# A change to a kernel

A Trainium2 kernel in raw Bass. Each change is traced through the code before it is run; then its result is given, and at the end why.

## The inputs

From the reference program:

~~~python
kernel_name = 'mk_seq_postln_d1_jaxref_r8_41af75'
~~~

The reference program's inputs, by name, type and shape:

~~~text
L0_attn_hidden_states: float32 [8, 512, 128]
L0_attn_W_in: float32 [512, 128]
L0_attn_conv_w: float32 [256, 4]
L0_attn_conv_b: float32 [256]
L0_attn_log_dt: float32 [256]
L0_attn_log_A_real: float32 [256, 8]
L0_attn_A_imag: float32 [256, 8]
L0_attn_C_re: float32 [256, 8]
L0_attn_C_im: float32 [256, 8]
L0_attn_D: float32 [256]
L0_attn_W_out: float32 [128, 256]
L0_ffn_gate_w: float32 [8, 128]
L0_ffn_gate_b: float32 [8]
L0_ffn_expert_bias: float32 [8]
L0_ffn_w1: float32 [8, 128, 512]
L0_ffn_b1: float32 [8, 512]
L0_ffn_w2: float32 [8, 512, 128]
L0_ffn_b2: float32 [8, 128]
~~~

## The kernel

This version passes the check below. Parts that the changes do not touch are left out, as marked.

~~~python
import math
from contextlib import ExitStack
import numpy as np
import concourse.bass as bass
from concourse import mybir
F32 = mybir.dt.float32
I32 = mybir.dt.int32
U32 = mybir.dt.uint32
ALU = mybir.AluOpType
ACT = mybir.ActivationFunctionType
AX = mybir.AxisListType
P = 128
BATCH, SEQ, DM = 8, 512, 128
CHAN, STATES, TAPS = 256, 8, 4
EXPERTS, DFF = 8, 512
TOKENS = BATCH * SEQ
CHUNK = P
CHUNKS = SEQ // CHUNK
TILES = TOKENS // P
PAIRS = TILES // 2
GH = 8
STRIPS, STRIP = 4, 32
PAIR = GH // STRIPS
GROUPS = CHAN // GH
LAGS = CHUNKS - 1
SCOLS = LAGS * BATCH
KLEN = CHUNK + 1
KROW = 2 * CHUNK
BLOCKS = TILES + EXPERTS - 1
REGION = TOKENS + P
EMPTY_ROW = EXPERTS // 2 * REGION
SLOT_ROWS = EMPTY_ROW + P
FILL_ROWS = 7
FILL_TURNS = SLOT_ROWS // P // FILL_ROWS
FILLS = (5, 5, 5, 4)
KINDS = EXPERTS + 1
MANY = 1000.0
EARLY_QUADS = 5
EARLY_BLOCKS = 12
assert EARLY_BLOCKS <= 4 * EARLY_QUADS - (EXPERTS - 1) and EARLY_BLOCKS % 4 == 0
QUADS = TILES // 4
ROW = DM + 4
TOKEN_COL = DM
NO_TOKEN = 1 << 17
FCH = DFF // P
EPS = 1e-5
MAGIC = float(1.5 * 2 ** 23)
TWO_PI = 6.2831850
QUARTER = float(math.pi / 2)
TURN = float(1.0 / (2.0 * math.pi))
T_SLOTS = 8
LAG_ORDER = (3, 1, 2)
X_BANKS, Z_BANKS = (4, 5, 0, 1), (2, 3, 6, 7)
LEAD = 3
A_BATCH = 4
XPAD = TAPS - 1
FIRST = 2 * GH
EARLY = 14
UP_BANKS, SLOT_BANKS, DOWN_BANKS = (0, 1, 4, 5), (2, 3), (6, 7)
AHEAD = 2
HT_LEAD, F1_LEAD = 3, 2
ROWS_RING, OUT_RING, STAGE_RING, DEEP = 12, 8, 4, 4
X1_RING = 8
assert EARLY_BLOCKS == ROWS_RING and BLOCKS == 3 * ROWS_RING + 3
def wait_past(engine, semaphore, count):
    if not isinstance(count, int) or count > 0:
        engine.wait_ge(semaphore, count)
def wait_apart(engine, semaphore, count):
    if not isinstance(count, int) or count > 0:
        engine.wait_ge(semaphore, count)
        engine.nop(nofuse=True)
def build(nc, hidden_t, w_in_t, conv_w, conv_b, states, d_skip, w_out, gate_w_t,
          gate_b, expert_bias, w1, b1, w2, b2, out):
    kext = nc.dram_tensor("kernel_rows", [CHAN, KROW], F32).ap()
    rows_dram = nc.dram_tensor("decay_and_turns", [2, P * GROUPS], F32).ap()
    toeplitz = bass.AP(kext.tensor, 0, [[1, P], [KROW, CHAN], [1, CHUNK]])
    slots_dram = nc.dram_tensor("dispatched_rows", [SLOT_ROWS, ROW], F32).ap()
    out_rows = out.rearrange("b l d -> (b l) d")
    ctx = ExitStack()
    with ctx:
        def sb(name, shape, dt=F32):
            return ctx.enter_context(nc.sbuf_tensor(name, shape, dt))
        def sem(name):
            return ctx.enter_context(nc.semaphore(name))
        banks = ctx.enter_context(nc.psum_tensor("banks", [P, 8 * 512], F32))
        bank = [banks[:, i * 512:(i + 1) * 512] for i in range(8)]
        def backwards(i, at, count):
            return bass.AP(banks[:, :].tensor, i * 512 + at, [[8 * 512, P], [CHUNK, count], [-1, CHUNK]])
        X = sb("X", [P, CHAN, TILES])
        Z = sb("Z", [P, CHAN, TILES])
        BR = sb("BR", [P, 3 * 4096])
        CR = sb("CR", [P, GROUPS * KLEN])
        TR = sb("TR", [P, T_SLOTS * GH * CHUNK])
        RE = sb("RE", [P, 4096 + 3840])
        RW, EN = RE[:, 0:4096], RE[:, 4096:]
# ... lines 96 to 104 left out
        XT = sb("XT", [P, A_BATCH, XPAD + SEQ])
# ... lines 106 to 108 left out
        BC = Wx[:, :, :].rearrange("p t c -> p (t c)").rearrange("p (k m c) -> p k m c", k=2, m=4)
        V = Win[:, 0:2 * GH * SCOLS].rearrange("p (k h c) -> p k h c", k=2, h=GH)
# ... lines 111 to 119 left out
        phase = sb("phase", [P, 1])
# ... lines 121 to 126 left out
        LATE = 2048 + 384
        before = Win[:, 2 * GH * SCOLS:]
# ... lines 129 to 134 left out
        XG = EN[:, 2816:3328].rearrange("p (k h t) -> p k h t", k=2, h=GH)
        YT = EN[:, 3328:3840].rearrange("p (k c) -> p k c", k=2)
        GT = RW[:, 0:2048].rearrange("p (s k c) -> p s k c", s=2, k=4)
# ... lines 138 to 145 left out
        LG = EN[:, 3712:3744].rearrange("p (k e) -> p k e", k=4)
        first = EN[:, 3744:3776].rearrange("p (k e) -> p k e", k=4)
        top = EN[:, 3776:3784].rearrange("p (i k) -> p i k", i=2)
        def late(at, shape, dt=F32):
            view = CR[:, LATE + 768 + at:LATE + 768 + at + shape]
            return view if dt == F32 else view.bitcast(dt)
# ... lines 152 to 154 left out
        free_row = EN[:, 2184:2192]
        brow = EN[:, 2200:2200 + BLOCKS + 1]
        row_steps = EN[:, 2240:2240 + (BLOCKS + 1) * KINDS].rearrange("p (b e) -> p b e", e=KINDS)
        back = EN[:, 2608:2608 + KINDS]
        base = EN[:, 2624:2624 + KINDS]
        bexpf = late(136, BLOCKS + 1)
        bexp = late(176, BLOCKS + 1, I32)
        cnt = late(400, 6 * KINDS).rearrange("p (i e) -> p i e", e=KINDS)
        erow = EN[:, 2192:2200]
        bstart = late(264, BLOCKS + 1)
        first_row = late(304, BLOCKS + 1, I32)
        OH = EN[:, 0:80].rearrange("p (s e k) -> p s e k", s=2, e=EXPERTS)
        upto = EN[:, 80:160].rearrange("p (s c) -> p s c", s=2)
        carry = EN[:, 192:232]
        full_from = EN[:, 232:248].rearrange("p (i e) -> p i e", i=2)
# ... lines 170 to 176 left out
        XS = rows_home[:, 0:ROWS_RING * ROW].rearrange("p (s c) -> p s c", s=ROWS_RING)
        F = rows_home[:, 2048:2048 + OUT_RING * DM].rearrange("p (s c) -> p s c", s=OUT_RING)
        stage_home = Z[:, :, :].rearrange("p t c -> p (t c)")
        WS = stage_home[:, 0:STAGE_RING * DFF].rearrange("p (s c) -> p s c", s=STAGE_RING)
        HT = stage_home[:, 2048:2048 + DEEP * DFF].rearrange("p (s c) -> p s c", s=DEEP)
# ... lines 182 to 264 left out
        s_pl = sem("places_step")
# ... lines 266 to 269 left out
        s_be2 = sem("block_experts_ready")
        s_first = sem("block_rows_ready")
# ... lines 272 to 292 left out
        LOG_DT, LOG_A, A_IM, C_RE, C_IM = range(5)
        (DT, EA, AR, AI, TURNS, TH, EM1, ER, CM1, WR, WI, T1, T2, PP, QQ, AXX, AYY, MX, RAT, PHI, AMP, DEN, T3,
         T4) = range(24)
        def block_of(step, behind):
            n = step - behind
            return n if 0 <= n < BLOCKS else None
        def table_values(engine, which, n, last):
            return nc.values_load_multi_w_load_instructions(
                which[0:1, n:n + 4] if isinstance(n, int) else which[0:1, bass.ds(n, 4)], engines=[engine.engine], min_val=0, max_val=last,
                skip_runtime_bounds_check_because="the table is counted on the chip and clamped to its range")[1]
        def projected(slot, k):
            at = (k % 2) * (DM + EXPERTS)
            return bank[2 + slot * 2 + k // 2][:, at:at + DM + EXPERTS]
        def all_projected(slot, first_col, cols):
            pair = banks[:, (2 + slot * 2) * 512:(4 + slot * 2) * 512].rearrange("p (b c) -> p b c", b=2)
            return pair[:, :, 0:2 * (DM + EXPERTS)].rearrange("p b (k c) -> p b k c", k=2)[:, :, :, first_col:first_col + cols]
        def quad_of(step, behind):
            n = step - behind
            if not 0 <= n < QUADS:
                return None
            return n, n % 2, (n + A_BATCH) % BATCH
        def stage_weights(queue, n, e):
            wait_past(queue, s_up, n - (STAGE_RING - 1))
            queue.dma_start(WS[:, n % STAGE_RING, :], w1.rearrange("e d f -> (e d) f")[bass.ds(e * P, P), :])\
                 .then_inc(s_ws[n % STAGE_RING], 16)
        def load_batch(queue, b):
            slot = b % A_BATCH
            queue.dma_start(XT[:, slot, XPAD:], hidden_t[:, b, :]).then_inc(s_xt[slot], 16)
        block = ctx.enter_context(nc.Block(no_gpsimd_drain=True))
        @block.sync
        def _(sp):
# ... lines 324 to 353 left out
            sp.wait_ge(s_kd, 16)
            sp.wait_ge(s_fill, 16 * len(FILLS))
            def load_toeplitz(r, k):
                group = r * T_SLOTS + k
                if not isinstance(r, int):
                    sp.wait_ge(s_tm, group - (T_SLOTS - 1))
                sp.dma_start(Tring[:, k, :, :], toeplitz[:, bass.ds(group * GH, GH), :]).then_inc(s_t[k], 16)
# ... lines 361 to 375 left out
            def load_slots(n, row):
                slot, turn = n % ROWS_RING, n // ROWS_RING
                if turn:
                    old = n - ROWS_RING
                    sp.wait_ge(s_out[old % OUT_RING], (old // OUT_RING + 1) * 16)
                sp.dma_start(XS[:, slot, :], slots_dram[bass.ds(row, P), :]).then_inc(s_xs[slot], 16)
            sp.wait_ge(s_be2, 1)
            experts = table_values(sp, bexp, 0, EXPERTS - 1)
            for n in range(STAGE_RING):
                stage_weights(sp, n, experts[n])
            sp.wait_ge(s_first, 1)
            rows = table_values(sp, first_row, 0, last_row)
            sp.wait_ge(s_tp, QUADS * 4)
            for n in range(EARLY_QUADS):
                sp.wait_ge(s_sc[(n + A_BATCH) % BATCH], 64)
            for n in range(4):
                load_slots(n, rows[n])
            for g in range(4, BLOCKS, 4):
                if g == EARLY_BLOCKS:
                    sp.wait_ge(s_be2, 2)
                    sp.wait_ge(s_first, 2)
                    for n in range(EARLY_QUADS, QUADS):
                        sp.wait_ge(s_sc[(n + A_BATCH) % BATCH], 64)
                rows = table_values(sp, first_row, g, last_row)
                experts = table_values(sp, bexp, g, EXPERTS - 1)
                for k in range(min(4, BLOCKS - g)):
                    load_slots(g + k, rows[k])
                    stage_weights(sp, g + k, experts[k])
            for k in range(OUT_RING):
                sp.wait_ge(s_out[k], 16 * ((BLOCKS - 1 - k) // OUT_RING + 1))
        @block.gpsimd
        def _(pool):
# ... lines 408 to 433 left out
            def group_tables(r, k):
                g = r * 2 + k
                wait_apart(pool, s_s, g - 1)
                one = bass.ds(g, 1)
                falls = decay.rearrange("p m (s n g) -> p (m s) n g", s=STRIPS, g=GROUPS)[:, :, :, one].rearrange("p m n g -> p m (n g)")
                nc.gpsimd.tensor_tensor(
                    BC[:, k, 0:LAGS, :].rearrange("p m (s r n) -> p (m s) r n", s=STRIPS, r=2),
                    Btab[:, :, :, :, :, one].rearrange("p m s r n g -> p (m s) r (n g)"),
                    falls.unsqueeze(2).to_broadcast([P, LAGS * STRIPS, 2, PAIR * STATES]), ALU.mult).then_inc(s_bc, 1)
# ... lines 443 to 445 left out
            def up_or_down(view, first_up, step_up, first_down, step_down):
                pairs = view.rearrange("p (q r) -> p r q", r=2)
                for r, at, step in ((0, first_up, step_up), (1, first_down, step_down)):
                    nc.gpsimd.iota(pairs[:, r, :], [[step, EXPERTS // 2]], base=at, channel_multiplier=0,
                                   allow_small_or_imprecise_dtypes=True)
# ... lines 451 to 470 left out
            def dispatch(s):
                at = quad_of(s, 0)
                if at:
                    n, slot, batch = at
                    wait_apart(pool, s_pos, n + 1)
                    wait_apart(pool, s_x1, n + 1)
                    if n == 0:
                        pool.wait_ge(s_rconst, 1)
                    for k in range(4):
                        pool.indirect_dma_start(slots_dram, bass.IndirectOffsetOnAxis(pos[:, batch, k:k + 1], 0),
                                                X1[:, batch, k, :], None).then_inc(s_sc[batch], 16)
# ... lines 482 to 513 left out
        def _(act):
# ... lines 515 to 524 left out
            def c_decay(groups):
                for g in groups:
                    last = nc.scalar.activation(Ctab[:, g, :], jrow[:, :], ACT.Exp, scale=sm[:, AR, g:g + 1])
                last.then_inc(s_ce, 1)
# ... lines 529 to 533 left out
            def keep_z(i, k):
                n = i * 4 + k
                if n == PAIRS - 1:
                    act.wait_ge(s_zlast, 1)
                else:
                    act.wait_ge(s_a, n + 1)
                nc.scalar.activation(z_pairs[:, :, k % 2, :, bass.ds(i * 2 + k // 2, 1)].rearrange("p c j b -> p j (c b)"),
                                     bank[Z_BANKS[k]][:, :].rearrange("p (j c) -> p j c", j=2), ACT.Copy).then_inc(s_z, 1)
            def state_sines(i):
                for q, scale, bias in ((1, TWO_PI, 0.0), (0, -TWO_PI, quarter[:, :])):
                    rows = Btab[:, LAG_ORDER[i] - 1, :, q, :, :].rearrange("p s n g -> p s (n g)")
                    act.wait_ge(s_bt, i * 2 + 2)
                    nc.scalar.activation(rows, rows, ACT.Sin, scale=scale, bias=bias).then_inc(s_bs, 1)
            def state_decay(lag):
                nc.scalar.activation(decay[:, lag, :], decay_row, ACT.Exp, scale=tau[:, lag:lag + 1]).then_inc(s_be, 1)
            def c_sines(half):
                part = turnsC[:, half * 16:half * 16 + 16, :].rearrange("p g j -> p (g j)")
                act.wait_ge(s_ct, half + 1)
                nc.scalar.activation(part, part, ACT.Sin, scale=TWO_PI).then_inc(s_cs, 1)
            def c_turns(half):
                act.wait_ge(s_phi, 1)
                for g in range(half * 16, half * 16 + 16):
                    last = nc.scalar.activation(turnsC[:, g, :], jrow[:, :], ACT.Identity, scale=sm[:, TURNS, g:g + 1],
                                                bias=sm[:, PHI, g:g + 1])
                last.then_inc(s_cl, 1)
# ... lines 559 to 589 left out
            def group_input(r, k):
                g = r * 2 + k
                wait_past(act, s_s, g - 1)
                nc.scalar.activation(XG[:, k, :, :], X[:, bass.ds(g * GH, GH), :], ACT.Silu).then_inc(s_xg, 1)
            def group_product(r, k):
                g = r * 2 + k
                wait_past(act, s_y, g)
                nc.scalar.activation(BC[:, k, LAGS, :], Ctab[:, bass.ds(g, 1), 1:KLEN].rearrange("p g j -> p (g j)"),
                                     ACT.Copy).then_inc(s_cc, 1)
                act.wait_ge(s_tm, g + 1)
                later_first = backwards(k, CHUNK - 1, 2)
                nc.scalar.activation(YT[:, k, :].rearrange("p (j u) -> p j u", j=2), later_first, ACT.Copy).then_inc(s_yt, 1)
# ... lines 602 to 608 left out
            def gate_silu(r):
                part = Z[:, bass.ds(r * 2 * GH, 2 * GH), :].rearrange("p c t -> p (c t)")
                nc.scalar.activation(part, part, ACT.Silu).then_inc(s_zs, 1)
            def groups_and_gate(r):
                for k in range(2):
                    group_product(r, k)
                    group_input(r + 1, k)
                gate_silu(r + 1)
# ... lines 617 to 622 left out
            def copy_gated(s):
                at = quad_of(s, 0)
                if at:
                    n, slot, batch = at
                    wait_past(act, s_o, n * 4 - 4)
                    for j in range(2 if n else 1):
                        act.wait_ge(s_tp, n * 4 + (j * 2 + 2))
                        nc.scalar.activation(GT[:, slot, j * 2:j * 2 + 2, :].rearrange("p k c -> p (k c)"), bank[j],
                                             ACT.Copy).then_inc(s_gt, 1)
            def squares(s):
                at = quad_of(s, 1)
                if at:
                    n, slot, batch = at
                    wait_past(act, s_rs, n - 1)
                    for k in range(4):
                        act.wait_ge(s_o, n * 4 + (k // 2 * 2 + 2))
                        wait_past(act, s_sq, n * 4 + k)
                        nc.scalar.activation(square, projected(slot, k)[:, 0:DM], ACT.Square,
                                             accum_out=ssq[:, slot, k:k + 1]).then_inc(s_sq, 1)
            def deviation(s):
                at = quad_of(s, 1)
                if at:
                    n, slot, batch = at
                    act.wait_ge(s_sq, n * 4 + 4)
                    act.wait_ge(s_sqrt, 1)
                    nc.scalar.activation(sd[:, slot, :], ssq[:, slot, :], ACT.Sqrt, scale=1.0 / DM, bias=epscol[:, :])\
                      .then_inc(s_sd, 1)
# ... lines 650 to 657 left out
            def copy_slots(t, j):
                n = t * DEEP + j
                act.wait_ge(s_ep, n + 1)
                wait_past(act, s_up, n - (DEEP - 1))
                nc.scalar.activation(XsT[:, j % DEEP, :], bank[SLOT_BANKS[j % 2]][:, 0:P], ACT.Copy).then_inc(s_ext, 1)
            def expert_deviations(t, j, part):
                act.wait_ge(s_f4, t * DEEP + (j + 1))
                nc.scalar.activation(esd[:, part], emv[:, part, 1], ACT.Sqrt, bias=epscol[:, :]).then_inc(s_f5, 1)
            def bias_and_relu(t, j, experts):
                n = t * DEEP + j
                act.wait_ge(s_up, n + 1)
                wait_past(act, s_dn, n - (DEEP - 1))
                for c in range(FCH):
                    last = nc.scalar.activation(HT[:, j, c * P:c * P + P], bank[UP_BANKS[j]][:, c * P:c * P + P],
                                                ACT.Relu, bias=B1[:, bass.ds(experts[j] * FCH + c, 1)])
                last.then_inc(s_ht, 1)
            def hidden_turn(t, blocks, deviations):
                experts = table_values(act, bexp, t * DEEP, EXPERTS - 1)
                for j in range(DEEP):
                    if j < blocks - 1 or blocks == DEEP:
                        copy_slots(t, j + 1)
                    if j % 2 and deviations:
                        expert_deviations(t, j - DEEP, slice(j - 1, j + 1))
                    if j < blocks:
                        bias_and_relu(t, j, experts)
            act.wait_ge(s_be2, 1)
            nc.scalar.activation(HT[:, 0, 0:1], epscol[:, :], ACT.Copy).then_inc(s_ht, HT_LEAD)
            act.wait_ge(s_ht, HT_LEAD)
            act.wait_ge(s_b1, 16)
            copy_slots(0, 0)
            hidden_turn(0, DEEP, False)
            hidden_turn(1, DEEP, True)
            act.wait_ge(s_be2, 3)
            turns = BLOCKS // DEEP
            with act.Fori(2, turns) as t:
                hidden_turn(t, DEEP, True)
            hidden_turn(turns, BLOCKS - turns * DEEP, True)
            expert_deviations(turns, 1, slice(0, 2))
            expert_deviations(turns, 2, slice(2, 3))
        @block.vector
        def _(dve):
            steps = [0]
            def done(instruction):
                steps[0] += 1
                instruction.then_inc(s_vstep, 1)
                dve.wait_ge(s_vstep, steps[0])
# ... lines 704 to 706 left out
            v = lambda i: sm[:, i, :]
            nc.vector.memset(one_row[:, :], 1.0).then_inc(s_one, 1)
            nc.vector.memset(rs[:, 0, :], 1.0).then_inc(s_v, LEAD)
            nc.vector.memset(rs[:, 1, :], 1.0).then_inc(s_yc, LEAD)
            dve.wait_ge(s_exp1, 1)
            dve.wait_ge(s_params, 16)
            done(stt(v(AR), v(DT), -1.0, v(EA), ALU.mult, ALU.mult))
            done(stt(v(AI), v(DT), TURN, prm[:, A_IM, :], ALU.mult, ALU.mult))
            nc.vector.tensor_copy(v(TURNS), v(AI)).then_inc(s_dec, 2)
            done(ts(smt[:, 1, :], v(AI), 0.5, None, ALU.mult))
            done(nc.vector.tensor_copy(smt[:, 0, :], v(AI)))
            done(ts(sm[:, T1:T1 + 2, :], smt[:, :, :], MAGIC, MAGIC, ALU.add, ALU.subtract))
            tt(smt[:, :, :], smt[:, :, :], sm[:, T1:T1 + 2, :], ALU.subtract).then_inc(s_ang, 1)
            dve.wait_ge(s_win, 16)
            dve.wait_ge(s_cwb, 2)
# ... lines 722 to 724 left out
            def bias(i, k):
                n = i * 4 + k
                dve.wait_ge(s_a, n + 1)
                b = bass.ds(i * 2 + k // 2, 1)
                tt(x_pairs[:, :, k % 2, :, b].rearrange("p c j b -> p j (c b)"),
                   bank[X_BANKS[k]][:, :].rearrange("p (j c) -> p j c", j=2),
                   cbias[:, :].unsqueeze(1).to_broadcast([P, 2, CHAN]), ALU.add).then_inc(s_xb, 1)
            def state_turns(i, step):
                lag = tau[:, LAG_ORDER[i] - 1:LAG_ORDER[i]]
                for half in range(2):
# ... lines 735 to 739 left out
                    if step == 0:
                        ts(cosine, row, lag, MAGIC, ALU.mult, ALU.add).then_inc(s_bw, 1)
                    elif step == 1:
                        ts(cosine, cosine, MAGIC, None, ALU.subtract).then_inc(s_bw, 1)
                    elif step == 2:
                        stt(sine, row, lag, cosine, ALU.mult, ALU.subtract).then_inc(s_bw, 1)
                    else:
                        stt(cosine, sine, -1.0, sine, ALU.mult, ALU.max).then_inc(s_bt, 1)
            dve.wait_ge(s_cb, 16)
            dve.wait_ge(s_const, 1)
# ... lines 750 to 792 left out
            def reflect(condition, about):
                done(ts(v(T2), v(PHI), -2.0, about, ALU.mult, ALU.add))
                done(tt(v(T2), v(T2), v(T1), ALU.mult))
                done(tt(v(PHI), v(PHI), v(T2), ALU.add))
# ... lines 797 to 810 left out
            def c_fraction(half):
                dve.wait_ge(s_cl, half + 1)
                wait_past(dve, s_ct, half)
                part, whole = turnsC[:, half * 16:half * 16 + 16, :], wholeC
                done(ts(whole, part, MAGIC, MAGIC, ALU.add, ALU.subtract))
                tt(part, part, whole, ALU.subtract).then_inc(s_ct, 1)
            def c_table(half):
                part = slice(half * 16, half * 16 + 16)
                dve.wait_ge(s_ce, 2)
                dve.wait_ge(s_cs, half + 1)
                tt(Ctab[:, part, :], Ctab[:, part, :], turnsC[:, part, :], ALU.mult).then_inc(s_c, 1)
# ... lines 822 to 866 left out
            def states(r, k):
                g = r * 2 + k
                dve.wait_ge(s_s, g + 1)
                wait_past(dve, s_y, g)
                shape = [P, STRIPS, PAIR, SCOLS]
                stt(V[:, k, :, :].rearrange("p (s h) c -> p s h c", s=STRIPS),
                    bank[6 + k][:, 0:PAIR * SCOLS].rearrange("p (h c) -> p h c", h=PAIR).unsqueeze(1).to_broadcast(shape),
                    sm[:, AMP, bass.ds(g, 1)],
                    mask8[:, :].rearrange("p (s h) -> p s h", s=STRIPS).unsqueeze(3).to_broadcast(shape), ALU.mult, ALU.mult)\
                    .then_inc(s_v, 1)
            def output(r, k):
                g = r * 2 + k
                group = X[:, bass.ds(g * GH, GH), :].rearrange("p h t -> p (h t)")
                gates = Z[:, bass.ds(g * GH, GH), :].rearrange("p h t -> p (h t)")
                dve.wait_ge(s_zs, r + 1)
                dve.wait_ge(s_y, g + 2)
                tt(group, bank[4 + k][:, 0:GH * TILES], gates, ALU.mult).then_inc(s_yc, 1)
# ... lines 884 to 896 left out
            dve.wait_ge(s_gwp, 1)
            nc.vector.tensor_copy(centre[:, DM:], bank[2][:, 0:EXPERTS]).then_inc(s_gw, 1)
            output(GROUPS // 2 - 1, 1)
            dve.wait_ge(s_wop, 1)
            nc.vector.tensor_copy(Wo.rearrange("p j c -> p (j c)"), bank[3][:, 0:2 * (DM + EXPERTS)])\
              .then_inc(s_wox, 1)
            def scale(s):
                at = quad_of(s, 1)
                if at:
                    n, slot, batch = at
                    dve.wait_ge(s_sd, n + 1)
                    nc.vector.reciprocal(rs[:, slot, :], sd[:, slot, :]).then_inc(s_rs, 1)
            def each_expert(a):
                return a.unsqueeze(2).to_broadcast([P, 4, EXPERTS])
            def hot(slot):
                return OH[:, slot, :, 0:4].rearrange("p e k -> p k e")
            def choose(s):
                at = quad_of(s, 1)
                if at:
                    n, slot, batch = at
                    dve.wait_ge(s_o, n * 4 + 4)
                    dve.wait_ge(s_rs, n + 1)
                    tt(LG.rearrange("p (b k) e -> p b k e", b=2), all_projected(slot, DM, EXPERTS),
                       rs[:, slot, :].rearrange("p (b k) -> p b k", b=2).unsqueeze(3).to_broadcast([P, 2, 2, EXPERTS]),
                       ALU.mult).then_inc(s_lg, 1)
                    dve.wait_ge(s_lg, n * 2 + 1)
                    tt(LG, LG, gbias[:, 2, :].unsqueeze(1).to_broadcast([P, 4, EXPERTS]), ALU.add).then_inc(s_lg, 1)
                    dve.wait_ge(s_lg, n * 2 + 2)
                    nc.vector.tensor_reduce(top[:, 0, :], LG, AX.X, ALU.max).then_inc(s_top, 1)
                    dve.wait_ge(s_top, n * 4 + 1)
                    tt(first, LG, each_expert(top[:, 0, :]), ALU.is_equal).then_inc(s_top, 1)
                    dve.wait_ge(s_top, n * 4 + 2)
                    tt(first, first, erow.unsqueeze(1).to_broadcast([P, 4, EXPERTS]), ALU.mult).then_inc(s_top, 1)
                    dve.wait_ge(s_top, n * 4 + 3)
                    nc.vector.tensor_reduce(top[:, 1, :], first, AX.X, ALU.max).then_inc(s_top, 1)
                    dve.wait_ge(s_top, n * 4 + 4)
                    tt(hot(slot), first, each_expert(top[:, 1, :]), ALU.is_equal).then_inc(s_oh, 1)
                    dve.wait_ge(s_oh, n + 1)
                    nc.vector.tensor_tensor_scan(upto[:, slot, :], carry, OH[:, slot, :, :].rearrange("p e k -> p (e k)"), 0.0,
                                                 ALU.mult, ALU.add).then_inc(s_upto, 1)
            def normalize_quad(s):
                at = quad_of(s, 1)
                if at:
                    n, slot, batch = at
                    tt(X1[:, batch, :, 0:DM].rearrange("p (b k) c -> p b k c", b=2), all_projected(slot, 0, DM),
                       rs[:, slot, :].rearrange("p (b k) -> p b k", b=2).unsqueeze(3).to_broadcast([P, 2, 2, DM]),
                       ALU.mult).then_inc(s_x1, 1)
            def places(s):
                at = quad_of(s, 2)
                if at:
                    n, slot, batch = at
                    dve.wait_ge(s_cp, n + 1)
                    wait_past(dve, s_pl, n * 4)
                    counted = bank[6 + slot][:, 0:40].rearrange("p (e k) -> p k e", e=EXPERTS)
                    tt(place, counted[:, 0:4, :], free_row.unsqueeze(1).to_broadcast([P, 4, EXPERTS]), ALU.add).then_inc(s_pl, 1)
                    dve.wait_ge(s_pl, n * 4 + 1)
                    tt(place, place, hot(slot), ALU.mult).then_inc(s_pl, 1)
                    tt(free_row, free_row, counted[:, 4, :], ALU.add).then_inc(s_pl, 1)
                    dve.wait_ge(s_pl, n * 4 + 3)
                    nc.vector.tensor_reduce(posf, place, AX.X, ALU.add).then_inc(s_pl, 1)
                    dve.wait_ge(s_pl, n * 4 + 4)
                    stt(pos[:, batch, :], posf, -1.0, posf, ALU.mult, ALU.max).then_inc(s_pos, 1)
            c = lambda i: cnt[:, i, :]
            blocks, taken = c(1)[:, 0:EXPERTS], c(5)[:, 0:EXPERTS]
            def kinds_of(at, end):
                count = end - at
                shape = [P, count, KINDS]
                return (count, lambda a: a.unsqueeze(1).to_broadcast(shape), brow[:, 0:count].unsqueeze(2).to_broadcast(shape),
                        passed[:, 0:count, :], begun[:, 0:count, :], block_rows[:, 0:count, :])
            def blocks_by_expert(quads, at):
                if at:
                    done(ts(taken, c(3)[:, 0:EXPERTS], -1.0, float(EARLY_BLOCKS), ALU.mult, ALU.add))
                    done(stt(taken, taken, 0.0, blocks, ALU.max, ALU.min))
                dve.wait_ge(s_pl, quads * 4)
                done(stt(blocks, free_row, 1.0 / P, full_from[:, 1 if at else 0, :], ALU.mult, ALU.subtract))
                done(ts(blocks, blocks, MAGIC, MAGIC, ALU.add, ALU.subtract))
                if at:
                    done(tt(blocks, blocks, taken, ALU.subtract))
                done(nc.vector.tensor_tensor_scan(c(2), ones[:, 0:1].to_broadcast([P, KINDS]), c(1), 0.0, ALU.mult, ALU.add))
            def experts_of_blocks(at, end):
                count, each_kind, each_block, over, under, rows = kinds_of(at, end)
                tt(c(3), c(2), c(1), ALU.subtract)
                done(tt(over, each_kind(c(2)), each_block, ALU.is_le))
                tt(under, each_kind(c(3)), each_block, ALU.is_le)
                done(nc.vector.tensor_reduce(bexpf[:, 0:count], over, AX.X, ALU.add))
                ts(bexp[:, at:end], bexpf[:, 0:count], EXPERTS - 1.0, None, ALU.min).then_inc(s_be2, 2 if at else 1)
                if at:
                    done(tt(c(4), c(3), c(5), ALU.subtract))
            def rows_of_kinds(at, end):
                count, each_kind, each_block, over, under, rows = kinds_of(at, end)
                tt(c(4), c(4) if at else c(3), back, ALU.mult)
                done(tt(under, under, over, ALU.subtract))
                done(tt(c(4), c(4), base, ALU.add))
            def rows_of_blocks(at, end):
                count, each_kind, each_block, over, under, rows = kinds_of(at, end)
                done(tt(rows, row_steps[:, 0:count, :], each_kind(c(4)), ALU.add))
                done(tt(rows, rows, under, ALU.mult))
                done(nc.vector.tensor_reduce(bstart[:, 0:count], rows, AX.X, ALU.add))
                nc.vector.tensor_copy(first_row[:, at:end], bstart[:, 0:count]).then_inc(s_first, 1)
                dve.wait_ge(s_first, 2 if at else 1)
            dve.wait_ge(s_yc, GROUPS + LEAD)
            dve.wait_ge(s_cconst, 2)
            dve.wait_ge(s_oc, 2)
            dve.wait_ge(s_rconst, 1)
            nc.vector.memset(rs[:, 0, :], 1.0).then_inc(s_f1, F1_LEAD)
            dve.wait_ge(s_f1, F1_LEAD)
            ts(full_from[:, 0, :], ebase, 1.0 / P, 0.5 - 0.5 / P, ALU.mult, ALU.add)
            done(ts(full_from[:, 1, :], ebase, 1.0 / P, 0.5 - 0.5 / P - (P - 1.0) / P, ALU.mult, ALU.add))
            dve.wait_ge(s_tp, 4)
            nc.vector.tensor_copy(GT[:, 0, 2:4, :].rearrange("p k c -> p (k c)"), bank[1]).then_inc(s_gt, 1)
            for s in range(QUADS + 2):
                places(s)
                scale(s)
                choose(s)
                normalize_quad(s)
                if s - 1 == EARLY_QUADS:
                    blocks_by_expert(EARLY_QUADS, 0)
                    experts_of_blocks(0, EARLY_BLOCKS)
                    rows_of_kinds(0, EARLY_BLOCKS)
                    rows_of_blocks(0, EARLY_BLOCKS)
            dve.wait_ge(s_ew, 32)
            dve.wait_ge(s_be2, 1)
            def residual(n):
                slot = n % OUT_RING
                dve.wait_ge(s_dn, n + 1)
                wait_past(dve, s_out[slot], n // OUT_RING * 16)
                tt(F[:, slot, :], bank[DOWN_BANKS[n % 2]][:, 0:P], XS[:, n % ROWS_RING, 0:DM], ALU.add).then_inc(s_f1, 1)
            def scales_of(n):
                last = min(n + 1, BLOCKS - 1)
                part = slice(n % DEEP, last % DEEP + 1)
                dve.wait_ge(s_f5, n // 2 + 1)
                nc.vector.reciprocal(ers[:, part], esd[:, part]).then_inc(s_f6, 1)
            def second_bias(n, e):
                slot = n % OUT_RING
                dve.wait_ge(s_f1, n + (F1_LEAD + 1))
                tt(F[:, slot, :], F[:, slot, :], B2[:, bass.ds(e, 1), :].rearrange("p e d -> p (e d)"), ALU.add)\
                  .then_inc(s_f2, 1)
            def normalize(n):
                slot, deep = n % OUT_RING, n % DEEP
                dve.wait_ge(s_f6, n // 2 + 1)
                ts(F[:, slot, :], F[:, slot, :], emv[:, deep, 0:1], ers[:, deep:deep + 1], ALU.subtract, ALU.mult)\
                  .then_inc(s_f7, 1)
            def moments(n):
                slot, deep = n % OUT_RING, n % DEEP
                dve.wait_ge(s_f2, n + 1)
                nc.vector.bn_stats(est[:, deep, :], F[:, slot, :]).then_inc(s_f3, 1)
                wait_apart(dve, s_f3, n + 1)
                nc.vector.bn_aggr(emv[:, deep, :], est[:, deep, :]).then_inc(s_f4, 1)
            experts = table_values(dve, bexp, 0, EXPERTS - 1)
            for new in range(BLOCKS + 2):
# ... lines 1047 to 1050 left out
                if new < BLOCKS:
                    second_bias(new, experts[new % 4])
                if new >= 2:
                    normalize(new - 2)
                if new < BLOCKS:
                    moments(new)
                    if new == 0:
                        blocks_by_expert(QUADS, EARLY_BLOCKS)
                    elif new == 1:
                        experts_of_blocks(EARLY_BLOCKS, BLOCKS + 1)
                    elif new == 2:
                        rows_of_kinds(EARLY_BLOCKS, BLOCKS + 1)
                    elif new == 3:
                        rows_of_blocks(EARLY_BLOCKS, BLOCKS + 1)
                    if new % 4 == 3 and new + 1 < BLOCKS:
                        if new + 1 == EARLY_BLOCKS:
                            dve.wait_ge(s_be2, 2)
                        experts = table_values(dve, bexp, new + 1, EXPERTS - 1)
        @block.tensor
        def _(pe):
            mm = nc.tensor.matmul
            def project(i, k):
                n = i * 4 + k
# ... lines 1074 to 1080 left out
                def project_x(j):
                    chunk = k % 2 * 2 + j
                    for tap in range(TAPS):
                        at = chunk * CHUNK + tap
                        last = mm(bank[X_BANKS[k]][:, j * CHAN:(j + 1) * CHAN], XT[:, slot, at:at + CHUNK], Wx[:, tap, :],
                                  start=(tap == 0), stop=(tap == TAPS - 1))
                    return last
                def project_z(j):
                    at = XPAD + (k % 2 * 2 + j) * CHUNK
                    return mm(bank[Z_BANKS[k]][:, j * CHAN:(j + 1) * CHAN], XT[:, slot, at:at + CHUNK], Win[:, CHAN:],
                              start=True, stop=True)
                if n < PAIRS - 1:
                    for j in range(2):
                        project_x(j)
                        last = project_z(j)
                    last.then_inc(s_a, 1)
                else:
                    project_x(0)
# ... lines 1099 to 1113 left out
            for q in range(4):
                for strip in range(4):
                    for half in range(2):
                        g = half * 16 + strip * 4 + q
                        last = mm(bank[half][strip * 32:strip * 32 + 32, 0:CHUNK], Sel[:, g, :], Ctab[:, g, 0:CHUNK],
                                  start=(q == 0), stop=(q == 3))
            last.then_inc(s_kp, 1)
            for i, k in steps[13:]:
                project(i, k)
            def sum_states(r, k):
# ... lines 1124 to 1130 left out
                for lag in range(LAGS):
                    cols = SCOLS - lag * BATCH
                    for strip in range(STRIPS):
                        at = slice(strip * STRIP, (strip + 1) * STRIP)
                        last = mm(out_s[at, :, lag * BATCH:], BC[:, k % 2, lag, at],
                                  xg[:, strip * PAIR:(strip + 1) * PAIR, 0:cols], start=(lag == 0), stop=(lag == LAGS - 1))
                last.then_inc(s_s, 1)
            def convolve(r, k):
                g = r * T_SLOTS + k
                yt = bank[k % 2]
                xg = XG[:, k % 2, :, :]
                pe.wait_ge(s_xg, g + 1)
                pe.wait_ge(s_t[k], (r + 1) * 16)
                pe.wait_ge(s_yt, g + (LEAD - 1))
                for h in range(GH):
                    at, part = h // 4 * P, h % 4 * TILES
                    last = mm(yt[part:part + TILES, at:at + P], xg[:, h, :], Tring[:, k, h, :], start=True, stop=True)
                last.then_inc(s_tm, 1)
            def finish(r, k):
                g, slot = r * T_SLOTS + k, k % 2
                y = bank[4 + slot]
                pe.wait_ge(s_yt, g + (LEAD + 1))
                pe.wait_ge(s_yc, g + (LEAD - 1))
                for j in range(2):
                    mm(y[:, j * P:(j + 1) * P], YT[:, slot, j * P:(j + 1) * P], ident[:, :], start=(j == 0), stop=False,
                       is_transpose=True)
                pe.wait_ge(s_v, g + (LEAD + 1))
                pe.wait_ge(s_cc, g + (LEAD + 1))
                mm(y[:, 0:GH * TILES].rearrange("p (h t) -> p h t", h=GH)[:, :, BATCH:], BC[:, slot, LAGS, :],
                   V[:, slot, :, :], start=False, stop=True).then_inc(s_y, 1)
# ... lines 1161 to 1176 left out
            for j in range(2):
                last = mm(bank[3][:, j * (DM + EXPERTS):(j + 1) * (DM + EXPERTS)], w_out_d[:, j * P:j * P + P], centre[:, :],
                          start=True, stop=True)
            last.then_inc(s_wop, 1)
            pe.wait_ge(s_yc, GROUPS + LEAD)
            def transpose_gated(s):
                at = quad_of(s, 0)
                if at:
                    n, slot, batch = at
                    for k in range(4):
                        wait_past(pe, s_gt, n * 2 + (k // 2 - 1))
                        for j in range(2):
                            at = (k % 2) * 256 + j * P
                            last = nc.tensor.transpose(bank[k // 2][:, at:at + P], X[:, j * P:j * P + P, batch + k * BATCH],
                                                       ident[:, :])
                        last.then_inc(s_tp, 1)
            def output_projection(s):
                at = quad_of(s, 1)
                if at:
                    n, slot, batch = at
                    wait_past(pe, s_x1, n - 1)
                    wait_past(pe, s_sq, (n - 1) * 4)
                    pe.wait_ge(s_wox, 1)
                    pe.wait_ge(s_xt[batch % A_BATCH], 32 + 16 * (batch < A_BATCH))
                    for k in range(4):
                        pe.wait_ge(s_gt, n * 2 + (k // 2 + 1 if n else 2))
                        at = XPAD + k * CHUNK
                        mm(projected(slot, k), XT[:, batch % A_BATCH, at:at + CHUNK], centre[:, :], start=True, stop=False)
                        for j in range(2):
                            last = mm(projected(slot, k), GT[:, slot, k, j * P:j * P + P], Wo[:, j, :], start=False,
                                      stop=(j == 1))
                        last.then_inc(s_o, 1)
            def count(s):
                at = quad_of(s, 2)
                if at:
                    n, slot, batch = at
                    pe.wait_ge(s_oh, n + 1)
                    pe.wait_ge(s_oc, 2)
                    wait_past(pe, s_pl, (n - 1) * 4)
                    counted = bank[6 + slot][:, 0:40]
                    mm(counted, before[:, :], OH[:, slot, :, :].rearrange("p e k -> p (e k)"), start=True, stop=False)
                    pe.wait_ge(s_upto, n + 1)
                    mm(counted, ones[:, :], upto[:, slot, :], start=False, stop=True).then_inc(s_cp, 1)
            pe.wait_ge(s_cconst, 2)
            for s in range(QUADS + 1):
                if s != 1:
                    transpose_gated(s)
                if s == 2:
                    count(s)
                output_projection(s)
                if s == 1:
                    transpose_gated(s)
                if s != 2:
                    count(s)
            def transpose_slots(r, m):
                n, slot = r * ROWS_RING + m, m % ROWS_RING
                pe.wait_ge(s_xs[slot], (r + (m // ROWS_RING + 1)) * 16)
                wait_past(pe, s_ext, n - 1)
                nc.tensor.transpose(bank[SLOT_BANKS[m % 2]][:, 0:P], XS[:, slot, 0:DM], ident[:, :]).then_inc(s_ep, 1)
            def up(r, m):
                n, stage = r * ROWS_RING + m, m % STAGE_RING
                pe.wait_ge(s_ws[stage], (r * (ROWS_RING // STAGE_RING) + (m // STAGE_RING + 1)) * 16)
                pe.wait_ge(s_ext, n + 1)
                wait_past(pe, s_ht, n + (HT_LEAD - 3))
                for c in range(FCH):
                    last = mm(bank[UP_BANKS[m % 4]][:, c * P:c * P + P], WS[:, stage, c * P:c * P + P], XsT[:, m % DEEP, :],
                              start=True, stop=True)
                last.then_inc(s_up, 1)
            def down(r, m, experts):
                n = r * ROWS_RING + m
                pe.wait_ge(s_ht, n + (HT_LEAD + 1))
                pe.wait_ge(s_f1, n + (F1_LEAD - 1))
                e = bass.ds(experts[m % 4], 1)
                for c in range(FCH):
                    last = mm(bank[DOWN_BANKS[m % 2]][:, 0:P], HT[:, m % DEEP, c * P:c * P + P],
                              W2[:, e, c * DM:(c + 1) * DM].rearrange("p e d -> p (e d)"),
                              start=(c == 0), stop=(c == FCH - 1))
                last.then_inc(s_dn, 1)
            pe.wait_ge(s_sq, (QUADS - 1) * 4)
            pe.wait_ge(s_x1, QUADS - 1)
            count(QUADS + 1)
            transpose_slots(0, 0)
            transpose_slots(0, 1)
            up(0, 0)
            pe.wait_ge(s_ew, 32)
            pe.wait_ge(s_be2, 1)
            pe.wait_ge(s_sq, QUADS * 4)
            pe.wait_ge(s_x1, QUADS)
            transpose_slots(0, 2)
            up(0, 1)
            pe.wait_ge(s_pl, QUADS * 4)
            with pe.Fori(0, BLOCKS // ROWS_RING) as r:
                pe.wait_ge(s_be2, r + 1)
                for m in range(ROWS_RING):
                    transpose_slots(r, m + 3)
                    up(r, m + 2)
                    if m % 4 == 0:
                        experts = table_values(pe, bexp, r * ROWS_RING + m, EXPERTS - 1)
                    down(r, m, experts)
            tail = BLOCKS // ROWS_RING
            up(tail, 2)
            experts = table_values(pe, bexp, BLOCKS - 3, EXPERTS - 1)
            for m in range(3):
                down(tail, m, experts)
_ORDER = ("hidden_t", "w_in_t", "conv_w", "conv_b", "states", "d_skip",
          "w_out", "gate_w_t", "gate_b", "expert_bias", "w1", "b1", "w2", "b2")
def kernel(**inputs):
# ... lines 1284 to 1288 left out
    def by_group(x):
        return x.reshape((GH, GROUPS) + x.shape[1:]).swapaxes(0, 1).reshape(x.shape)
    def by_state(x):
        x = x.reshape(STRIPS, PAIR, GROUPS, STATES).transpose(0, 1, 3, 2).reshape(STRIPS, 1, PAIR * STATES, GROUPS)
        return _np.concatenate([x, x], axis=1).reshape(P, GROUPS)
# ... lines 1294 to 1315 left out
    for name in _ORDER:
        x = _np.ascontiguousarray(laid[name])
        arrays[name] = x
        args.append(nc.dram_tensor(name, x.shape, _mybir.dt.from_np(x.dtype), kind="ExternalInput").ap())
    args.append(nc.dram_tensor("out", (BATCH, SEQ, DM), F32, kind="ExternalOutput").ap())
# ... lines 1321 to 1324 left out
~~~

## The check

Each version is built for the chip and then run in the instruction-level simulator with its race detector on. The run must end, and the outputs must be finite and agree with the reference within bounds. A version can fail by a data race, a semaphore race, a deadlock, NaN or inf, wrong values, a read of memory that it has not written, or a refusal by the build. The simulator fills memory that was never written with NaN and refuses most reads of bytes that still belong to an earlier tile.

## Change 1, to the kernel above

~~~diff
--- before.py
+++ after.py
@@ -35,9 +35,10 @@
 FILLS = (5, 5, 5, 4)
 KINDS = EXPERTS + 1
 MANY = 1000.0
-EARLY_QUADS = 5
-EARLY_BLOCKS = 12
-assert EARLY_BLOCKS <= 4 * EARLY_QUADS - (EXPERTS - 1) and EARLY_BLOCKS % 4 == 0
+PHASE_QUADS = (4, 6, TILES // 4)
+PHASE_BLOCKS = (0, 8, 16)
+TABLES_READY = (1, 4, 12)
+assert all(end <= 4 * quads - (EXPERTS - 1) and end % 4 == 0 for quads, end in zip(PHASE_QUADS, PHASE_BLOCKS[1:]))
 QUADS = TILES // 4
 ROW = DM + 4
 TOKEN_COL = DM
@@ -61,7 +62,7 @@
 HT_LEAD, F1_LEAD = 3, 2
 ROWS_RING, OUT_RING, STAGE_RING, DEEP = 12, 8, 4, 4
 X1_RING = 8
-assert EARLY_BLOCKS == ROWS_RING and BLOCKS == 3 * ROWS_RING + 3
+assert BLOCKS == 3 * ROWS_RING + 3
 def wait_past(engine, semaphore, count):
     if not isinstance(count, int) or count > 0:
         engine.wait_ge(semaphore, count)
@@ -160,6 +161,7 @@
         bexpf = late(136, BLOCKS + 1)
         bexp = late(176, BLOCKS + 1, I32)
         cnt = late(400, 6 * KINDS).rearrange("p (i e) -> p i e", e=KINDS)
+        six_quads = late(460, EXPERTS)
         erow = EN[:, 2192:2200]
         bstart = late(264, BLOCKS + 1)
         first_row = late(304, BLOCKS + 1, I32)
@@ -386,15 +388,16 @@
             sp.wait_ge(s_first, 1)
             rows = table_values(sp, first_row, 0, last_row)
             sp.wait_ge(s_tp, QUADS * 4)
-            for n in range(EARLY_QUADS):
+            for n in range(PHASE_QUADS[0]):
                 sp.wait_ge(s_sc[(n + A_BATCH) % BATCH], 64)
             for n in range(4):
                 load_slots(n, rows[n])
             for g in range(4, BLOCKS, 4):
-                if g == EARLY_BLOCKS:
-                    sp.wait_ge(s_be2, 2)
-                    sp.wait_ge(s_first, 2)
-                    for n in range(EARLY_QUADS, QUADS):
+                if g in PHASE_BLOCKS:
+                    phase = PHASE_BLOCKS.index(g)
+                    sp.wait_ge(s_be2, TABLES_READY[phase])
+                    sp.wait_ge(s_first, phase + 1)
+                    for n in range(PHASE_QUADS[phase - 1], PHASE_QUADS[phase]):
                         sp.wait_ge(s_sc[(n + A_BATCH) % BATCH], 64)
                 rows = table_values(sp, first_row, g, last_row)
                 experts = table_values(sp, bexp, g, EXPERTS - 1)
@@ -687,9 +690,9 @@
             copy_slots(0, 0)
             hidden_turn(0, DEEP, False)
             hidden_turn(1, DEEP, True)
-            act.wait_ge(s_be2, 3)
             turns = BLOCKS // DEEP
             with act.Fori(2, turns) as t:
+                act.wait_ge(s_be2, t + 1)
                 hidden_turn(t, DEEP, True)
             hidden_turn(turns, BLOCKS - turns * DEEP, True)
             expert_deviations(turns, 1, slice(0, 2))
@@ -963,37 +966,48 @@
                 shape = [P, count, KINDS]
                 return (count, lambda a: a.unsqueeze(1).to_broadcast(shape), brow[:, 0:count].unsqueeze(2).to_broadcast(shape),
                         passed[:, 0:count, :], begun[:, 0:count, :], block_rows[:, 0:count, :])
-            def blocks_by_expert(quads, at):
+            def blocks_by_expert(phase):
+                at, quads, last = PHASE_BLOCKS[phase], PHASE_QUADS[phase], phase == len(PHASE_BLOCKS) - 1
                 if at:
-                    done(ts(taken, c(3)[:, 0:EXPERTS], -1.0, float(EARLY_BLOCKS), ALU.mult, ALU.add))
-                    done(stt(taken, taken, 0.0, blocks, ALU.max, ALU.min))
-                dve.wait_ge(s_pl, quads * 4)
-                done(stt(blocks, free_row, 1.0 / P, full_from[:, 1 if at else 0, :], ALU.mult, ALU.subtract))
+                    new = c(0)[:, 0:EXPERTS] if phase > 1 else taken
+                    done(ts(new, c(3)[:, 0:EXPERTS], -1.0, float(at - PHASE_BLOCKS[phase - 1]), ALU.mult, ALU.add))
+                    done(stt(new, new, 0.0, blocks, ALU.max, ALU.min))
+                    if phase > 1:
+                        done(tt(taken, taken, new, ALU.add))
+                if phase != 1:
+                    dve.wait_ge(s_pl, quads * 4)
+                done(stt(blocks, six_quads if phase == 1 else free_row, 1.0 / P, full_from[:, 1 if last else 0, :], ALU.mult, ALU.subtract))
                 done(ts(blocks, blocks, MAGIC, MAGIC, ALU.add, ALU.subtract))
                 if at:
                     done(tt(blocks, blocks, taken, ALU.subtract))
                 done(nc.vector.tensor_tensor_scan(c(2), ones[:, 0:1].to_broadcast([P, KINDS]), c(1), 0.0, ALU.mult, ALU.add))
-            def experts_of_blocks(at, end):
+            def ends(phase):
+                return PHASE_BLOCKS[phase], PHASE_BLOCKS[phase + 1] if phase + 1 < len(PHASE_BLOCKS) else BLOCKS + 1
+            def experts_of_blocks(phase):
+                at, end = ends(phase)
                 count, each_kind, each_block, over, under, rows = kinds_of(at, end)
                 tt(c(3), c(2), c(1), ALU.subtract)
                 done(tt(over, each_kind(c(2)), each_block, ALU.is_le))
                 tt(under, each_kind(c(3)), each_block, ALU.is_le)
                 done(nc.vector.tensor_reduce(bexpf[:, 0:count], over, AX.X, ALU.add))
-                ts(bexp[:, at:end], bexpf[:, 0:count], EXPERTS - 1.0, None, ALU.min).then_inc(s_be2, 2 if at else 1)
+                ts(bexp[:, at:end], bexpf[:, 0:count], EXPERTS - 1.0, None, ALU.min)\
+                    .then_inc(s_be2, TABLES_READY[phase] - (TABLES_READY[phase - 1] if phase else 0))
                 if at:
                     done(tt(c(4), c(3), c(5), ALU.subtract))
-            def rows_of_kinds(at, end):
+            def rows_of_kinds(phase):
+                at, end = ends(phase)
                 count, each_kind, each_block, over, under, rows = kinds_of(at, end)
                 tt(c(4), c(4) if at else c(3), back, ALU.mult)
                 done(tt(under, under, over, ALU.subtract))
                 done(tt(c(4), c(4), base, ALU.add))
-            def rows_of_blocks(at, end):
+            def rows_of_blocks(phase):
+                at, end = ends(phase)
                 count, each_kind, each_block, over, under, rows = kinds_of(at, end)
                 done(tt(rows, row_steps[:, 0:count, :], each_kind(c(4)), ALU.add))
                 done(tt(rows, rows, under, ALU.mult))
                 done(nc.vector.tensor_reduce(bstart[:, 0:count], rows, AX.X, ALU.add))
                 nc.vector.tensor_copy(first_row[:, at:end], bstart[:, 0:count]).then_inc(s_first, 1)
-                dve.wait_ge(s_first, 2 if at else 1)
+                dve.wait_ge(s_first, phase + 1)
             dve.wait_ge(s_yc, GROUPS + LEAD)
             dve.wait_ge(s_cconst, 2)
             dve.wait_ge(s_oc, 2)
@@ -1009,11 +1023,14 @@
                 scale(s)
                 choose(s)
                 normalize_quad(s)
-                if s - 1 == EARLY_QUADS:
-                    blocks_by_expert(EARLY_QUADS, 0)
-                    experts_of_blocks(0, EARLY_BLOCKS)
-                    rows_of_kinds(0, EARLY_BLOCKS)
-                    rows_of_blocks(0, EARLY_BLOCKS)
+                if s - 1 == PHASE_QUADS[1]:
+                    dve.wait_ge(s_pl, PHASE_QUADS[1] * 4)
+                    done(nc.vector.tensor_copy(six_quads, free_row))
+                if s - 1 == PHASE_QUADS[0]:
+                    blocks_by_expert(0)
+                    experts_of_blocks(0)
+                    rows_of_kinds(0)
+                    rows_of_blocks(0)
             dve.wait_ge(s_ew, 32)
             dve.wait_ge(s_be2, 1)
             def residual(n):
@@ -1054,17 +1071,12 @@
                     normalize(new - 2)
                 if new < BLOCKS:
                     moments(new)
-                    if new == 0:
-                        blocks_by_expert(QUADS, EARLY_BLOCKS)
-                    elif new == 1:
-                        experts_of_blocks(EARLY_BLOCKS, BLOCKS + 1)
-                    elif new == 2:
-                        rows_of_kinds(EARLY_BLOCKS, BLOCKS + 1)
-                    elif new == 3:
-                        rows_of_blocks(EARLY_BLOCKS, BLOCKS + 1)
+                    part, which = new % 4, new // 4 + 1
+                    if which < len(PHASE_BLOCKS):
+                        (blocks_by_expert, experts_of_blocks, rows_of_kinds, rows_of_blocks)[part](which)
                     if new % 4 == 3 and new + 1 < BLOCKS:
-                        if new + 1 == EARLY_BLOCKS:
-                            dve.wait_ge(s_be2, 2)
+                        if new + 1 in PHASE_BLOCKS:
+                            dve.wait_ge(s_be2, TABLES_READY[PHASE_BLOCKS.index(new + 1)])
                         experts = table_values(dve, bexp, new + 1, EXPERTS - 1)
         @block.tensor
         def _(pe):
@@ -1226,7 +1238,7 @@
                 output_projection(s)
                 if s == 1:
                     transpose_gated(s)
-                if s != 2:
+                if s != 2 and s != QUADS:
                     count(s)
             def transpose_slots(r, m):
                 n, slot = r * ROWS_RING + m, m % ROWS_RING
@@ -1254,23 +1266,24 @@
                 last.then_inc(s_dn, 1)
             pe.wait_ge(s_sq, (QUADS - 1) * 4)
             pe.wait_ge(s_x1, QUADS - 1)
-            count(QUADS + 1)
             transpose_slots(0, 0)
             transpose_slots(0, 1)
             up(0, 0)
+            count(QUADS)
+            transpose_slots(0, 2)
+            up(0, 1)
+            count(QUADS + 1)
             pe.wait_ge(s_ew, 32)
             pe.wait_ge(s_be2, 1)
             pe.wait_ge(s_sq, QUADS * 4)
             pe.wait_ge(s_x1, QUADS)
-            transpose_slots(0, 2)
-            up(0, 1)
             pe.wait_ge(s_pl, QUADS * 4)
             with pe.Fori(0, BLOCKS // ROWS_RING) as r:
-                pe.wait_ge(s_be2, r + 1)
                 for m in range(ROWS_RING):
                     transpose_slots(r, m + 3)
                     up(r, m + 2)
                     if m % 4 == 0:
+                        pe.wait_ge(s_be2, (r * 3 + 1, r * 5 + 1, r * 4 + 4)[m // 4])
                         experts = table_values(pe, bexp, r * ROWS_RING + m, EXPERTS - 1)
                     down(r, m, experts)
             tail = BLOCKS // ROWS_RING
~~~

### Trace

1. Hunks in order.
 - Constants: `PHASE_QUADS = (4, 6, 8)`, `PHASE_BLOCKS = (0, 8, 16)` and `TABLES_READY = (1, 4, 12)` replace the early pair. One assert is reduced.
 - New `six_quads = late(460, EXPERTS)` in CR.
 - SP: slot loads are gated in three phases on `s_be2`, `s_first` and `s_sc`.
 - ACT: `act.wait_ge(s_be2, t + 1)` moves inside the Fori.
 - DVE: the table functions take a phase, use `c(0)`, and bump `s_be2` by 1, 3, 8. A snapshot of `free_row` is added, phase 0 runs a step earlier, and the block loop runs phases 1 and 2.
 - PE: `count(QUADS)` moves behind `up(0, 0)`. `transpose_slots(0, 2)` and `up(0, 1)` come before `count(QUADS + 1)`. The `s_be2` wait goes to each fourth block.

2. Constants. TILES is 32, BLOCKS is 39. The assert tests 8 <= 16-7 = 9 and 16 <= 24-7 = 17, both true. Four quads are 16 blocks of 128 tokens, and eight experts leave at least 9 full blocks, so 8 are always available; six quads leave at least 17 for 16.

3. `six_quads` address: CR has 32*129 = 4128 columns. The late base is 2432+768 = 3200, so the buffer is columns 3660 to 3667. `cnt` is 3600 to 3653, so no printed late view overlaps; views on lines 152-154 are left out. The first writer is the tensor_copy after `wait_ge(s_pl, 24)`; the reader is phase 1. DVE waits `s_yc >= GROUPS + LEAD` before either.

4. Does the snapshot hold exactly six quads? It runs at s = 7. `places(7)` handles n = 5 and takes `s_pl` to 24, including the free_row add. `places(8)` comes later on the same queue, and `done` waits for the copy. It holds quads 0 to 5. Phase 0 at s = 5 comes after `places(5)`, n = 3, with `s_pl` 16, so its wait is met.

5. Table arithmetic. Phase 0: blocks are the full blocks, c(2) the ends, c(3) the starts. Phase 1 forms taken = min(max(8 - c(3), 0), blocks), then overwrites blocks with floor(six_quads) minus taken. Phase 2 puts min(max(16-8 - c(3), 0), blocks) in c(0) from phase 1's c(3) and blocks, which `rows_of_kinds` does not touch, adds it to taken, then uses `full_from[:, 1]` on the final free_row. c(0) is written before it is read. The block number is relative to the phase, since `brow[:, 0:count]` starts at zero, and c(4) = c(3) - taken restores the position within an expert. Counts are 8, 8 and 24; the old second count was 28, so the scratch is not exceeded. Column 8 of c(5) is still not rewritten. The new dependent steps are each wrapped in `done`, which meets the Trainium skill's VectorE warning that the DRAIN does not make a read after a write safe.

6. Do `s_be2` waits match the table columns? Values go 1, 4, 12, from DVE only. ACT t = 2 waits 3, met by 4 (blocks 8-11). t = 3 waits 4 (12-15). t = 4 waits 5, met only by 12 (16-19). t = 8 waits 9. PE r = 0 waits 1, 1, 4 for blocks 0, 4, 8. r = 1 waits 4, 6, 8 for blocks 12, 16, 20. r = 2 waits 7, 11, 12. Every read follows its phase's write. DVE waits 4 before block 8 and 12 before block 16; the loads at 4 and 12 lie in phases already passed. No wait has two candidate producers.

7. Can the lookahead deadlock? SP at g = 8 needs `s_first` 2, raised at DVE new = 3, which needs `s_dn` 4. PE first wants block 8 in `transpose_slots(0, 8)` at m = 5, after down 4. ACT wants it at t = 1, j = 3 in `copy_slots(1, 4)`, ahead of the deviations for blocks 2 and 3. DVE needs those in `normalize(2)` at new = 4, after `s_first` 2. At new = 3 only `normalize(1)` is needed, whose deviations ACT makes at t = 1, j = 1. For block 16: `s_first` 3 comes at new = 7, and PE wants it at block 13. Closed by these distances; the short stretch on lines 1047-1050 is left out.

8. SP data: phase 0 waits the scatters of quads 0-3, phase 1 adds 4 and 5, phase 2 adds 6 and 7. Each is 4*16 = 64 on its batch semaphore. Only full blocks of the covered quads are read in the first two phases, so a row being scattered later is not one being loaded. The local `phase` in the SP function hides the tensor `phase`; no printed SP line uses the tensor, and lines 324-353 are left out.

9. PE reordering, deadlock. Does `up(0, 0)` before `count(8)` close a cycle? It needs XS and WS, so `s_be2` and `s_first` of 1 (DVE s = 5), scatters of quads 0-3 (`s_pos` 4, s = 5), and `s_tp` 32 (PE, issued). It needs `s_ext` 1 from ACT, which must pass its own loop: `squares(8)` needs `s_rs` 6, given by scale at s = 6, and `s_o` from `output_projection(8)`, issued. DVE stalls at `places(8)` for `s_cp` 7, after everything named. PE's `s_x1` 7 comes from s = 7. Then `count(8)` frees `places(8)`, `choose(8)` gives `s_oh` 8, and `count(9)` runs. ACT also waits `s_b1`; the B1 load's own gate is left out and is an open point.

10. PE reordering, PSUM. Slot banks 2, 3 held quad 6: readers are closed by `s_sq` 28 and `s_x1` 7, and choose's read by its `s_lg` wait before normalize. Quad 7 sits in banks 4, 5, untouched until `up(0, 2)`, which follows `s_sq` 32 and `s_x1` 8. `up(0, 1)` writes bank 1, whose last gated copy is covered by `s_gt` 16 in `output_projection(8)`. `transpose_slots(0, 2)` returns to bank 2 after `s_ext` 1. Counts use banks 6 and 7; `count(8)` waits `s_pl` 20 and `count(9)` 24, the previous readers of each bank. `down` comes after `s_pl` 32. No collision of the kind the Trainium skill's PSUM page describes is found.

11. PE reordering, SBUF. ACT may now write XsT while counts still read `before`, OH, upto and ones. XsT's home is left out. HT and WS lie in Z, whose gates ended by `s_yc`. `before` spans the last 128 columns of Win, too small for XsT's 4*128, and OH and upto lie within EN 0 to 159. Nothing printed overlaps.

12. Weighing. The riskiest new order is `up(0, 0)` before `count(QUADS)`: it is closed by `s_first` 1 rising at s = 5, independent of both late counts. Table reads close by the values in step 6. What remains is the unseen gate of B1, the home of XsT and the neighbours of `six_quads`. The printed lines point to a pass.

Verdict before the run: it passes the check (chance of passing: 77 in 100).

### Result

The version passed the check. It also gave the right result on a Trainium2 chip.

## Why change 1 passed

A near version failed with a data race:

~~~text
RaceCondition: Single-core race (core 0)
READ(dispatched_rows) without proper synchronization with prior op WRITE(dispatched_rows) that updates rows_dispatched2 to 16, but this READ only waited on rows_dispatched2 >= 0. Both are SDMA packets (numbered per (queue, engine) ring, over the whole run, in the order their producers registered them): prior is packet #25 on SWDGE queue 0 (qPoolDynamic) engine 0; current is packets on HWDGE queue of SP (qSPDynamicHW) engines 0,1,2,3,4,5,6,7,8,9,10,11,12,13,14,15 (#82 on engine 0): different DMA queues, and nothing but a waited semaphore orders packets across queues. Remedy: wait the earlier DM [cut]
[cut]
~~~

From that version to this one:

~~~diff
--- before.py
+++ after.py
@@ -162,4 +162,5 @@
         bexp = late(176, BLOCKS + 1, I32)
         cnt = late(400, 6 * KINDS).rearrange("p (i e) -> p i e", e=KINDS)
+        six_quads = late(460, EXPERTS)
         erow = EN[:, 2192:2200]
         bstart = late(264, BLOCKS + 1)
@@ -974,6 +975,7 @@
                     if phase > 1:
                         done(tt(taken, taken, new, ALU.add))
-                dve.wait_ge(s_pl, quads * 4)
-                done(stt(blocks, free_row, 1.0 / P, full_from[:, 1 if last else 0, :], ALU.mult, ALU.subtract))
+                if phase != 1:
+                    dve.wait_ge(s_pl, quads * 4)
+                done(stt(blocks, six_quads if phase == 1 else free_row, 1.0 / P, full_from[:, 1 if last else 0, :], ALU.mult, ALU.subtract))
                 done(ts(blocks, blocks, MAGIC, MAGIC, ALU.add, ALU.subtract))
                 if at:
@@ -1022,4 +1024,7 @@
                 choose(s)
                 normalize_quad(s)
+                if s - 1 == PHASE_QUADS[1]:
+                    dve.wait_ge(s_pl, PHASE_QUADS[1] * 4)
+                    done(nc.vector.tensor_copy(six_quads, free_row))
                 if s - 1 == PHASE_QUADS[0]:
                     blocks_by_expert(0)
~~~

The easiest place to break is the row count behind phase 1. Its code runs inside the block loop at `new` 0, after `places` has run for all eight quads, so `free_row` then counts all eight. For blocks 8 to 15, SP has waited only on the scatters of quads 0 to 5: `for n in range(PHASE_QUADS[phase - 1], PHASE_QUADS[phase])`.

Two lines keep the count and the waits in step. `nc.vector.tensor_copy(six_quads, free_row)` runs at s = 7, after `places(7)` and before `places(8)`. Phase 1 then reads `six_quads if phase == 1 else free_row`.

The near version waited `s_pl` for `quads * 4`, but a semaphore minimum cannot rewind `free_row`. Its phase 1 could call blocks full that held rows of quads 6 and 7. Quad 6 has batch (6 + 4) % 8 = 2, which matches the message: a `dispatched_rows` read on SP's queue, `rows_dispatched2` waited only to 0, against a write on the Pool queue that raises it to 16. `rows_dispatched2` is likely `s_sc[2]`, whose naming line is left out.

The rule comes from the message, which says that nothing but a waited semaphore orders packets across queues, and from the Trainium skill's DMA page, which says to wait on the first DMA's completion semaphore before issuing the dependent DMA.

The trace in hindsight. The forecast was right, and its cause stands. Step 4 decided it, with step 8: the snapshot "holds quads 0 to 5" (`s_pl` 24, six times four), and SP waits those six quads' scatters before blocks 8 to 15. Neither step spelled out that a live `free_row` would be the failure; step 4 asked whether the snapshot holds exactly six quads, and step 12 named the new PE order as the main risk instead.

Steps 3, 7, 8, 9 and 11 rested partly on left-out lines: the neighbours of `six_quads`, the short stretch in the DVE loop, SP's use of `phase`, the gate of the B1 load and the home of XsT. The pass settles these for the simulator run, and the correct chip result agrees for the run made there.

To carry over. When a change computes a table of ready blocks in phases from a running count, check that each phase's count is frozen at exactly the quads whose scatter semaphores the loader waits on. A wait for a minimum progress value does not stop the count from having moved further.
